# Expert-weight staging regions, late-expert splitting in halves, and the gather-slot and attention-add schedule of the fused attention and MoE kernel

A Trainium2 kernel in raw Bass, reviewed for correctness before it was run.

## The reference

~~~python
import numpy as np
import jax
import jax.numpy as jnp
def _softmax(x, axis=-1):
    return jax.nn.softmax(x, axis=axis)
def _gelu(x):
    return jax.nn.gelu(x, approximate=True)
def _silu(x):
    return jax.nn.silu(x)
def _sigmoid(x):
    return jax.nn.sigmoid(x)
def _layernorm(x, axis=-1, eps=1e-05):
    m = jnp.mean(x, axis=axis, keepdims=True)
    v = jnp.var(x, axis=axis, keepdims=True)
    return (x - m) / jnp.sqrt(v + eps)
def _scatter_add(tgt, idx, src, axis=0):
    return tgt.at[idx].add(src)
def _segment_sum(src, seg, n):
    return jax.ops.segment_sum(src, seg, n)
kernel_name = 'mk_prb_d1_jaxref_r8_723270'
def setup_inputs(seed: int=0):
    np.random.seed(seed)
    _w = jnp.asarray
    def _L0_attn_setup():
        import jax, jax.numpy as jnp
        import numpy as np
        B, N, E = (4, 512, 256)
        H_DIM = 256
        HEADS = 16
        DH = H_DIM // HEADS
        LN_EPS = 1e-05
        def _heads(t):
            b, n, _ = t.shape
            return t.reshape(b, n, HEADS, DH).transpose(0, 2, 1, 3)
        def _layernorm(x, g, b):
            mu = jnp.mean(x, axis=-1, keepdims=True)
            var = jnp.mean(jnp.square(x - mu), axis=-1, keepdims=True)
            return (x - mu) * jax.lax.rsqrt(var + LN_EPS) * g + b
        key = jax.random.key(seed)
        ks = jax.random.split(key, 10)
        s = 1.0 / np.sqrt(E)
        so = 1.0 / np.sqrt(H_DIM)
        return {'x': jax.random.normal(ks[0], (B, N, E), jnp.float32), 'Wqk': jax.random.normal(ks[1], (E, H_DIM), jnp.float32) * s, 'bqk': jnp.zeros((H_DIM,), jnp.float32), 'Wv': jax.random.normal(ks[2], (E, H_DIM), jnp.float32) * s, 'bv': jnp.zeros((H_DIM,), jnp.float32), 'Wu': jax.random.normal(ks[3], (E, H_DIM), jnp.float32) * s, 'bu': jnp.zeros((H_DIM,), jnp.float32), 'Wo': jax.random.normal(ks[4], (H_DIM, E), jnp.float32) * so, 'bo': jnp.zeros((E,), jnp.float32), 'ln_g': jnp.ones((H_DIM,), jnp.float32), 'ln_b': jnp.zeros((H_DIM,), jnp.float32)}
    _L0_attn_in = _L0_attn_setup()
    def _L0_ffn_setup():
        import jax, jax.numpy as jnp
        import numpy as np
        NUM_ACT = 2
        key = jax.random.key(seed)
        k1, k2, k3, k4, k5 = jax.random.split(key, 5)
        B, S, D, I, E = (4, 64, 256, 512, 8)
        x = jax.random.normal(k1, (B, S, D), dtype=jnp.float32)
        gate_w = jax.random.normal(k2, (E, D), dtype=jnp.float32) * 0.02
        w1 = jax.random.normal(k3, (E, I, D), dtype=jnp.float32) * 0.02
        w2 = jax.random.normal(k4, (E, D, I), dtype=jnp.float32) * 0.02
        w3 = jax.random.normal(k5, (E, I, D), dtype=jnp.float32) * 0.02
        return {'x': x, 'gate_w': gate_w, 'w1': w1, 'w2': w2, 'w3': w3}
    _L0_ffn_in = _L0_ffn_setup()
    _d = {'L0_attn_x': _L0_attn_in['x'], 'L0_attn_Wqk': _L0_attn_in['Wqk'], 'L0_attn_bqk': _L0_attn_in['bqk'], 'L0_attn_Wv': _L0_attn_in['Wv'], 'L0_attn_bv': _L0_attn_in['bv'], 'L0_attn_Wu': _L0_attn_in['Wu'], 'L0_attn_bu': _L0_attn_in['bu'], 'L0_attn_Wo': _L0_attn_in['Wo'], 'L0_attn_bo': _L0_attn_in['bo'], 'L0_attn_ln_g': _L0_attn_in['ln_g'], 'L0_attn_ln_b': _L0_attn_in['ln_b'], 'L0_ffn_gate_w': _L0_ffn_in['gate_w'], 'L0_ffn_w1': _L0_ffn_in['w1'], 'L0_ffn_w2': _L0_ffn_in['w2'], 'L0_ffn_w3': _L0_ffn_in['w3']}
    _x0 = _d['L0_attn_x']
    _d['L0_attn_x'] = jax.random.normal(jax.random.fold_in(jax.random.key(seed), 1), (2, 1024, 256), dtype=_x0.dtype)
    del _x0
    return _d
def reference(L0_attn_x, L0_attn_Wqk, L0_attn_bqk, L0_attn_Wv, L0_attn_bv, L0_attn_Wu, L0_attn_bu, L0_attn_Wo, L0_attn_bo, L0_attn_ln_g, L0_attn_ln_b, L0_ffn_gate_w, L0_ffn_w1, L0_ffn_w2, L0_ffn_w3):
    def _L0_attn_ref(x, Wqk, bqk, Wv, bv, Wu, bu, Wo, bo, ln_g, ln_b):
        import jax, jax.numpy as jnp
        import numpy as np
        B, N, E = (4, 512, 256)
        H_DIM = 256
        HEADS = 16
        DH = H_DIM // HEADS
        LN_EPS = 1e-05
        def _heads(t):
            b, n, _ = t.shape
            return t.reshape(b, n, HEADS, DH).transpose(0, 2, 1, 3)
        def _layernorm(x, g, b):
            mu = jnp.mean(x, axis=-1, keepdims=True)
            var = jnp.mean(jnp.square(x - mu), axis=-1, keepdims=True)
            return (x - mu) * jax.lax.rsqrt(var + LN_EPS) * g + b
        q = x @ Wqk + bqk
        k = x @ Wqk + bqk
        v = jax.nn.silu(x @ Wv + bv)
        u = jax.nn.silu(x @ Wu + bu)
        q = jax.nn.elu(_heads(q))
        kh = jax.nn.elu(_heads(k))
        vh = _heads(v)
        kv = jnp.einsum('bhnd,bhne->bhde', kh, vh)
        out = jnp.einsum('bhnd,bhde->bhne', q, kv)
        out = out.transpose(0, 2, 1, 3).reshape(x.shape[0], x.shape[1], H_DIM)
        out = _layernorm(out, ln_g, ln_b)
        out = u * out
        return out @ Wo + bo
    def _L0_ffn_ref(x, gate_w, w1, w2, w3):
        import jax, jax.numpy as jnp
        import numpy as np
        NUM_ACT = 2
        B, S, D = x.shape
        xt = x.reshape(-1, D)
        scores = jnp.einsum('ti,ei->te', xt, gate_w)
        probs = jax.nn.softmax(scores, axis=-1)
        expert_weights, expert_indices = jax.lax.top_k(probs, NUM_ACT)
        expert_weights = expert_weights / expert_weights.sum(axis=-1, keepdims=True)
        x1 = jax.nn.silu(jnp.einsum('ti,eoi->teo', xt, w1))
        x3 = jnp.einsum('ti,eoi->teo', xt, w3)
        expert_outs_all = jnp.einsum('teo,eio->tei', x1 * x3, w2)
        sel = jnp.take_along_axis(expert_outs_all, expert_indices[:, :, None], axis=1)
        out = jnp.einsum('tai,ta->ti', sel, expert_weights)
        return out.reshape(B, S, D)
    x = L0_attn_x
    xn = _layernorm(x, axis=-1)
    x = x + _L0_attn_ref(xn, L0_attn_Wqk, L0_attn_bqk, L0_attn_Wv, L0_attn_bv, L0_attn_Wu, L0_attn_bu, L0_attn_Wo, L0_attn_bo, L0_attn_ln_g, L0_attn_ln_b) + _L0_ffn_ref(xn, L0_ffn_gate_w, L0_ffn_w1, L0_ffn_w2, L0_ffn_w3)
    return x
_drawn_inputs = setup_inputs
def setup_inputs(seed=0):
    import zlib
    import numpy as np
    out = dict(_drawn_inputs(seed))
    spreads = {'L0_attn_bqk': (0.0, 0.1),
     'L0_attn_bv': (0.0, 0.1),
     'L0_attn_bu': (0.0, 0.1),
     'L0_attn_bo': (0.0, 0.1),
     'L0_attn_ln_g': (1.0, 0.2),
     'L0_attn_ln_b': (0.0, 0.1)}
    factors = {'L0_ffn_gate_w': 4.509, 'L0_ffn_w1': 3.966, 'L0_ffn_w2': 3.923, 'L0_ffn_w3': 3.924}
    for name, (base, spread) in spreads.items():
        noise = np.random.default_rng([zlib.crc32(name.encode()), seed]).standard_normal(out[name].shape)
        drawn = base * np.exp(spread * noise) if base else spread * noise
        out[name] = jnp.asarray(drawn.astype(out[name].dtype))
    for name, factor in factors.items():
        out[name] = (out[name] * factor).astype(out[name].dtype)
    return out
~~~

## The kernel before

This version passed the check below.

Parts that the change does not touch are left out, as marked.

~~~python
import math
from contextlib import ExitStack
import concourse.bass as bass
from concourse import mybir
F32 = mybir.dt.float32
F16 = mybir.dt.float16
I32 = mybir.dt.int32
ALU = mybir.AluOpType
ACT = mybir.ActivationFunctionType
AX = mybir.AxisListType
P = 128
D = 256
KD = D // P
TOKENS = 2048
BATCHES = 2
TT = TOKENS // P
TB = TT // BATCHES
NP = TT // 2
HD = 16
E = 8
I = 512
IC = I // P
TOPK = 2
ST = TOPK * TOKENS // P + E - 1
SPARE = 2 * P
NV = 3
WCOLS = 2 * KD * I + IC * D
W1, W3, W2 = 0, KD * I, 2 * KD * I
AC = E + 4 * D
GATE, WU, WQ, WO = 0, E, E + D, E + 3 * D
SCALE = 64.0
K_SCALE = SCALE
V_SCALE = 2.0 * SCALE
KV_SCALE = 1.0 / K_SCALE
EPS = 1e-5
BIG = 1e30
CH = 4
XM = CH + (TT - CH) // 2
DVE_TURNED = (5, 9, 13)
DVE_LO = 13
NEWTON = 3
RING = 8
GATE_SCALE = 1024.0
EARLY = 5
FEW = 4
PLACES = 16
PAIR_AT = [4 + 3 * p for p in range(NP)]
FIN_AFTER = {PAIR_AT[2 * i + 1] + 4: (2 * i, 2 * i + 2) for i in range(NP // 2)}
ROUTE_WORDS = 3 * TT * E + 2 * TOPK * TT * E + 6 * TT + TOPK * TT + E * TT + 3 * E + E * E \
    + 2 * ST * (E - 1) + 4 * ST
RSQRT_OPS = 2 + 3 * NEWTON
def build(nc, x, wattn, wexp, params, bias_rows, out):
    ctx = ExitStack()
    with ctx:
        def sb(name, shape, dt=F32):
            return ctx.enter_context(nc.sbuf_tensor(name, shape, dt))
        def psum(name):
            return ctx.enter_context(nc.psum_tensor(name, [P, 512], F32))
        def sem(name):
            return ctx.enter_context(nc.semaphore(name))
        def view(base, start, shape, dt=F32):
            n = 1
            for s in shape:
                n *= s
            words = n if dt != F16 else n // 2
            v = base[:, start:start + words]
            if dt != F32:
# ... lines 68 to 126 left out
        v32 = [view(area, 4 * D * r + 2 * D, [2, D]) for r in range(2)]
        krow = [view(area, 2048 + 1024 * i, [CH, 2 * D], F16) for i in range(2)]
        n32 = view(area, 512, [2, D])
        n16 = view(area, 1024, [2, 2 * D], F16)
        yT = view(area, 1536, [KD, 2 * P])
        z32 = view(area, 2048, [KD * 2 * P])
        z16 = view(area, 2560, [2, KD * 2 * P], F16)
        stats2 = view(area, 3584, [2, 6])
        mv2 = view(area, 3600, [2, 2])
        rstd2 = view(area, 3608, [2])
        sums16 = xrow16[:, :, :].rearrange("p t c -> p (t c)")
        stage = sums16.bitcast(F32)
        lo_hot = sums16[:, 0:TOPK * TT * P].rearrange("p (n c) -> p n c", c=P)
        rows16 = sums16[:, TOPK * TT * P:TOPK * TT * (P + NV * ST)].rearrange("p (n v s) -> p n v s", v=NV, s=ST)
        xg = [xg_all[:, r, :].rearrange("p (c i) -> p c i", i=P) for r in range(4)]
        hi_hot = xg_all[:, :, :].rearrange("p r c -> p (r c)")[:, 0:TOPK * TT * ST].rearrange(
            "p (n s) -> p n s", s=ST)
        s32 = [view(stage, I * r, [I]) for r in range(2)]
        xgr = [view(stage, I * 6 + D * r, [2 * D], F16) for r in range(FEW)]
        xgr += [view(regions, E * WCOLS + D * (4 + r), [2 * D], F16) for r in range(PLACES)]
        h16 = [view(stage, I * (2 + r), [2, I], F16) for r in range(2)]
        hT = [view(stage, I * (4 + r), [2 * IC, P], F16) for r in range(2)]
        ysb = [view(area, at, [D]) for at in (0, D, 3072, 3072 + D)]
        ysb += [view(regions, E * WCOLS + D * r, [D]) for r in range(RING - 4)]
        bank = [psum(f"bank{i}") for i in range(8)]
        ps_gate, ps_route, ps_total, ps_rows = bank[0], bank[1], bank[4], bank[0]
        ps_k, ps_v, ps_kv = (bank[2], bank[6]), (bank[3], bank[7]), bank[4:6]
        ps_x, ps_u = bank[2:4] + bank[6:8], bank[6:8]
        ps_a, ps_b = bank[0:2], bank[2:4]
        ps_y = bank[4:6]
        ps_c0, ps_c1 = bank[6], bank[7]
        xsplit = nc.dram_tensor("xsplit", [TOKENS, 2 * D], F16, kind="Internal").ap()
# ... lines 159 to 162 left out
        bias_loaded = sem("bias_loaded")
        raw_loaded = [sem(f"raw_loaded{e}") for e in range(E)]
        pool_const = sem("pool_const")
        consts_ready = sem("consts_ready")
        log_scale_set = sem("log_scale_set")
        qv_bias_loaded = sem("qv_bias_loaded")
        bias_hi = sem("bias_hi")
        bias_scaled = sem("bias_scaled")
        bias_lo = sem("bias_lo")
        warm_done = sem("warm_done")
        attn_hi = sem("attn_hi")
        attn_lo = sem("attn_lo")
        w_hi = sem("w_hi")
        w_lo = sem("w_lo")
        shift_ready = sem("shift_ready")
        st_done = sem("st_done")
        mv_done = sem("mv_done")
        rstd_done = sem("rstd_done")
        xn_ready = sem("xn_ready")
        xh_ready = sem("xh_ready")
        xl_ready = sem("xl_ready")
        xl_dve = sem("xl_dve")
        x_turned = sem("x_turned")
        xT_act = sem("xT_act")
# ... lines 187 to 196 left out
        split_stored = sem("split_stored")
        hi_hot_ready = sem("hi_hot_ready")
        rows_ready = sem("rows_ready")
        rows_done = sem("rows_done")
        row_in_ready = sem("row_in_ready")
        row_out_ready = sem("row_out_ready")
        row_gate_ready = sem("row_gate_ready")
        added_ready = sem("added_ready")
        tiles_ready = sem("tiles_ready")
        gathered = [sem(f"gathered{r}") for r in range(FEW + PLACES)]
        k_done = sem("k_done")
        v_done = sem("v_done")
        exps_ready = sem("exps_ready")
        kv32_ready = sem("kv32_ready")
        kh_ready = sem("kh_ready")
        kl_ready = sem("kl_ready")
        kT_done = [sem(f"kT_done{i}") for i in range(2)]
        kv_mm = sem("kv_mm")
        kvm_ready = sem("kvm_ready")
        kv_hi = sem("kv_hi")
        kv_ready = sem("kv_ready")
        xg_loaded = [sem(f"xg_loaded{r}") for r in range(4)]
        hT_done = [sem(f"hT_done{r}") for r in range(2)]
        a_done = sem("a_done")
# ... lines 221 to 247 left out
        def wait(eng, semaphore, value):
            if not (isinstance(value, int) and value <= 0):
                eng.wait_ge(semaphore, value)
        def fin(p):
            return uT[:, p * KD * 2 * P:(p + 1) * KD * 2 * P]
        x_tiles = x.rearrange("(t p) d -> p t d", p=P)
        out_pairs = out[0:TOKENS, :].rearrange("(i j p) d -> p i j d", j=2, p=P)
        split_tiles = xsplit.rearrange("(t p) c -> p t c", p=P)
        def place(t):
            return t % FEW if t < 2 * FEW else FEW + t % PLACES
        def visit(t):
            return t // FEW if t < 2 * FEW else (t - 2 * FEW) // PLACES
        def phase(t, back):
            return PAIR_AT.index(t - back) if t - back in PAIR_AT else None
        block = ctx.enter_context(nc.Block())
        @block.sync
        def _(sp):
            sp.dma_start(view(area, 0, [CH, D]), x_tiles[:, 0:CH, :]).then_inc(x_first, 16)
            sp.dma_start(qv_bias[:], bias_rows[0:2 * D].partition_broadcast(2)).then_inc(qv_bias_loaded, 16)
            sp.dma_start(view(area, CH * D, [XM - CH, D]), x_tiles[:, CH:XM, :]).then_inc(x_mid, 16)
            sp.dma_start(view(area, XM * D, [TT - XM, D]), x_tiles[:, XM:TT, :]).then_inc(x_last, 16)
            sp.dma_start(attn32, wattn).then_inc(attn_loaded, 16)
            sp.dma_start(par[:], params).then_inc(bias_loaded, 16)
            sp.dma_start(o_bias[:], bias_rows[2 * D:3 * D].partition_broadcast(P)).then_inc(bias_loaded, 16)
            def load_expert(e):
                sp.dma_start(regions[:, (e + 2) * WCOLS:(e + 3) * WCOLS], wexp[e]).then_inc(raw_loaded[e], 16)
            def store_split(c):
                last = CH * (c + 1)
                sp.wait_ge(xl_ready, min(last, DVE_LO))
                if last > DVE_LO:
                    sp.wait_ge(xl_dve, last - DVE_LO)
                sp.dma_start(split_tiles[:, CH * c:last, :], xrow16[:, CH * c:last, :]).then_inc(split_stored, 16)
            load_expert(0)
            load_expert(1)
            for c in range(TT // CH):
                store_split(c)
                load_expert(2 + c)
            load_expert(E - 2)
            sp.wait_ge(attn_lo, 1 + KD)
            load_expert(E - 1)
            def transpose_k(g):
                sp.wait_ge(kl_ready, 2 * (g + 1))
                sp.dma_start_transpose(kT[:, CH * g:CH * (g + 1), :, :].rearrange("p t c i -> p (t c) i"),
                                       krow[g % 2][:, :, :].rearrange("p t d -> p (t d)")).then_inc(kT_done[g % 2], 16)
            def load_x(t):
                sp.wait_ge(gathered[place(t)], 16 * (visit(t) + 1))
                wait(sp, b_done, t - 3)
                sp.dma_start_transpose(xg[t % 4], xgr[place(t)]).then_inc(xg_loaded[t % 4], 16)
            def turn_h(t):
                sp.wait_ge(hl_ready, t + 1)
                wait(sp, y_done, t - 1)
                sp.dma_start_transpose(hT[t % 2], h16[t % 2][:, :, :].rearrange("p h i -> p (h i)")
                                       ).then_inc(hT_done[t % 2], 16)
            for t in range(3):
                load_x(t)
# ... lines 303 to 308 left out
            for i in range(2):
                sp.wait_ge(y_added[i], 16 * (1 + (ST + 1 - i) // 2))
            sp.wait_ge(fin_added, 16 * NP)
        @block.gpsimd
        def _(pool):
# ... lines 314 to 333 left out
            g.iota(row_no[:], pattern=[[0, 1]], base=0, channel_multiplier=1,
                   allow_small_or_imprecise_dtypes=True).then_inc(pool_const, 1)
            pool.wait_ge(pool_const, 13)
            g.affine_select(out=ident[:], in_=ident[:], compare_op=ALU.not_equal, fill=1.0, base=0,
                            pattern=[[-1, P]], channel_multiplier=1).then_inc(pool_const, 1)
# ... lines 339 to 345 left out
            g.memset(step128[:, 0:1], -1.0).then_inc(pool_const, 1)
            pool.wait_ge(pool_const, 18)
            g.affine_select(out=blocks, in_=blocks, compare_op=ALU.is_ge, fill=0.0, base=HD - 1,
                            pattern=[[HD, P // HD], [0, HD]], channel_multiplier=-1).then_inc(consts_ready, 1)
            pool.wait_ge(qv_bias_loaded, 16)
            g.tensor_scalar(qv_bias[:, 0:D], qv_bias[:, 0:D], SCALE, SCALE, ALU.mult, ALU.add
                            ).then_inc(bias_scaled, 1)
            g.tensor_scalar(qv_bias[:, D:2 * D], qv_bias[:, D:2 * D], SCALE, None, ALU.mult
                            ).then_inc(bias_scaled, 1)
            for t in range(DVE_LO):
                pool.wait_ge(xh_ready, t + 1)
                g.tensor_tensor(xrow16[:, t, D:2 * D], xn32[:, t, :], xrow16[:, t, 0:D],
                                ALU.subtract).then_inc(xl_ready, 1)
            pool.wait_ge(bias_hi, 1)
            g.tensor_scalar(qv_bias32, qv_bias16[:], row_no[:, 0:1], None, ALU.mult).then_inc(bias_lo, 1)
            pool.wait_ge(bias_lo, 1)
            g.tensor_tensor(qv_bias16[:], qv_bias, qv_bias32, ALU.subtract).then_inc(bias_lo, 1)
            pool.wait_ge(split_stored, 16 * (TT // CH))
            pool.wait_ge(row_in_ready, 1)
            def gather(t):
                if FEW <= t < 2 * FEW:
                    pool.wait_ge(xg_loaded[t % 4], 16)
                if t == 2 * FEW:
                    pool.wait_ge(w_lo, E)
                if t >= 2 * FEW + PLACES:
                    pool.wait_ge(xg_loaded[t % 4], 16 * ((t - PLACES) // 4 + 1))
                g.indirect_dma_start(xgr[place(t)], None, xsplit,
                                     bass.IndirectOffsetOnAxis(ap=row_in[:, t:t + 1], axis=0)
                                     ).then_inc(gathered[place(t)], 16)
            for t in range(FEW):
                gather(t)
            g.dma_start(out[0:TOKENS, :].rearrange("(p t) d -> p (t d)", p=P),
                        x.rearrange("(p t) d -> p (t d)", p=P)).then_inc(y_added[0], 16)
            g.dma_start(out[TOKENS:TOKENS + SPARE, :], x[0:SPARE, :]).then_inc(y_added[1], 16)
            for t in range(FEW, 2 * FEW):
                gather(t)
            def added_first(t, i):
                return pool.value_load(added_before[0:1, i, t:t + 1], min_val=16, max_val=16 * (ST + 1))
            def add_expert(t):
                pool.wait_ge(y_ready, t + 1)
                for i in range(2):
                    pool.wait_ge(y_added[i], added_first(t, i))
                    pool.sem_inc(held, 1)
                pool.wait_ge(y_added[t % 2], 16 * (1 + t // 2))
                g.indirect_dma_start(out, bass.IndirectOffsetOnAxis(ap=row_out[:, t:t + 1], axis=0),
                                     ysb[t % RING], None, compute_op=ALU.add).then_inc(y_added[t % 2], 16)
            def add_attention(p0, p1, n):
                for i in range(2):
                    pool.wait_ge(y_added[i], 16 * (1 + (n + 1 - i) // 2))
                for p in range(p0, p1):
                    pool.wait_ge(fin_ready, p + 1)
                    g.dma_start(out_pairs[:, p, :, :], fin(p).rearrange("p (j d) -> p j d", d=D),
                                accum_op=ALU.add).then_inc(fin_added, 16)
                for t in range(2 * FEW + PLACES + 3 * p0, min(ST, 2 * FEW + PLACES + 3 * p1)):
                    gather(t)
                pool.wait_ge(fin_added, 16 * p1)
            pool.wait_ge(added_ready, 1)
            pool.wait_ge(row_out_ready, 1)
            for t in range(ST):
                if t in FIN_AFTER:
                    add_attention(*FIN_AFTER[t], t)
                for later in range(2 * FEW + 2 * (t - 2), 2 * FEW + 2 * (t - 1)):
                    if 2 * FEW <= later < 2 * FEW + PLACES:
                        gather(later)
                add_expert(t)
        @block.scalar
        def _(act):
            a = nc.scalar
            act.wait_ge(log_scale_set, 1)
            a.activation(warm[:], log_scale[:], ACT.Exp).then_inc(warm_done, 1)
            act.wait_ge(bias_scaled, 2)
            a.activation(qv_bias16[:], qv_bias, ACT.Copy).then_inc(bias_hi, 1)
            def x_hi(t):
                act.wait_ge(xn_ready, t + 1)
                a.activation(xrow16[:, t, 0:D], xn32[:, t, :], ACT.Copy).then_inc(xh_ready, 1)
            def xT_out(t):
                act.wait_ge(x_turned, t + 1)
                a.activation(xT[:, t, :, :].rearrange("p c i -> p (c i)"), ps_x[t % CH][:],
                             ACT.Copy).then_inc(xT_act, 1)
            act.wait_ge(shift_ready, 1)
            for t in range(CH):
                a.activation(xn32[:, t, :], view(area, t * D, [D]), ACT.Identity, bias=shift[:, t:t + 1],
                             scale=rstd[:, t:t + 1]).then_inc(xn_ready, 1)
                x_hi(t)
            for t in range(CH):
                xT_out(t)
            act.wait_ge(attn_loaded, 16)
            a.activation(wa16[:, 0, :], attn32, ACT.Copy, scale=SCALE).then_inc(attn_hi, 1)
            x_hi(CH)
            x_hi(CH + 1)
            x_hi(CH + 2)
            for t in range(CH, TT):
                for more in (2 * t - 1, 2 * t):
                    if more < TT:
                        x_hi(more)
                if t not in DVE_TURNED:
                    xT_out(t)
            def raw(e):
                return regions[:, (e + 2) * WCOLS:(e + 3) * WCOLS]
            def hi(e):
                act.wait_ge(raw_loaded[e], 16)
                a.activation(w16[:, e, 0, :], raw(e), ACT.Copy, scale=SCALE).then_inc(w_hi, 1)
            act.wait_ge(bias_lo, 2)
            hi(0)
            act.wait_ge(gap_ready, 1)
            a.activation(gate2[:], gap_in[:], ACT.Exp, scale=1.0 / SCALE).then_inc(gexp_ready, 1)
            def exps(p):
                if p >= 2:
                    act.wait_ge(kl_ready, p - 1)
                    act.wait_ge(kv_mm, p - 1)
                act.wait_ge(k_done, p + 1)
                a.activation(k32[p % 2].rearrange("p j d -> p (j d)"), ps_k[p % 2][:], ACT.Exp,
                             bias=log_scale[:, 0:1], scale=1.0 / SCALE).then_inc(exps_ready, 1)
                act.wait_ge(v_done, p + 1)
                a.activation(v32[p % 2].rearrange("p j d -> p (j d)"), ps_v[p % 2][:], ACT.Tanh, scale=0.5 / SCALE
                             ).then_inc(exps_ready, 1)
            def k_pair(p):
                return krow[p // 2 % 2][:, 2 * (p % 2):2 * (p % 2) + 2, :]
            def halves(p):
                if p == 4 or p == 6:
# ... lines 466 to 469 left out
                act.wait_ge(kv32_ready, 2 * (p + 1))
                a.activation(k_pair(p)[:, :, 0:D], k32[p % 2], ACT.Copy, bias=-SCALE).then_inc(kh_ready, 1)
                a.activation(k32[p % 2], k32[p % 2], ACT.Copy, bias=-SCALE).then_inc(kh_ready, 1)
            def kv_halves(b):
                act.wait_ge(kvm_ready, 2 * (b + 1))
                a.activation(kv16[:, b, 0, :], kvm[:, :, :].rearrange("p c d -> p (c d)"), ACT.Copy
                             ).then_inc(kv_hi, 1)
            def u_out(p):
# ... lines 478 to 480 left out
                for c in range(KD):
                    a.activation(uT[:, (p * KD + c) * 2 * P:(p * KD + c + 1) * 2 * P],
                                 ps_u[p % 2][:, c * 2 * P:(c + 1) * 2 * P], ACT.Identity,
                                 bias=par[:, 0, c:c + 1], scale=1.0 / SCALE).then_inc(uT_ready, 1)
            exps(0)
            hi(1)
            for p in range(4):
                u_out(p)
            halves(0)
            for p in range(4, NP):
                u_out(p)
            exps(1)
            exps(2)
            halves(1)
            act.wait_ge(w_lo, 1)
            hi(2)
            exps(3)
            halves(2)
            act.wait_ge(w_lo, 2)
            hi(3)
            exps(4)
            halves(3)
            exps(5)
            kv_halves(0)
            halves(4)
            act.wait_ge(w_lo, 3)
            hi(4)
            exps(6)
            halves(5)
            exps(7)
            halves(6)
            halves(7)
            a.activation(warm[:], log_scale[:], ACT.Silu).then_inc(warm_done, 1)
            kv_halves(1)
            def silu(t):
                act.wait_ge(a_done, t + 1)
                wait(act, hl_ready, t - 1)
                a.activation(s32[t % 2], ps_a[t % 2][:], ACT.Silu, scale=1.0 / SCALE).then_inc(s_ready, 1)
            def h_hi(t):
                act.wait_ge(h_ready, t + 1)
                wait(act, hT_done[t % 2], 16 * (t // 2))
                a.activation(h16[t % 2][:, 0, :], s32[t % 2], ACT.Copy).then_inc(hh_ready, 1)
            def y_out(t):
                act.wait_ge(y_done, t + 1)
                if t == 0:
                    act.wait_ge(row_gate_ready, 1)
                    for i in range(2):
                        act.wait_ge(kT_done[i], 8 * (TT // CH))
                if t == 4:
                    act.wait_ge(w_lo, 7)
                if t >= RING:
                    act.wait_ge(y_added[t % 2], 16 * (2 + (t - RING) // 2))
                a.activation(ysb[t % RING], ps_y[t % 2][:, 0:D], ACT.Copy, scale=row_gate[:, t:t + 1]
                             ).then_inc(y_ready, 1)
            def u_gates(p):
                if p == 0:
                    act.wait_ge(uT_ready, KD * NP)
                a.activation(fin(p), fin(p), ACT.Silu).then_inc(gates_ready, 1)
            def n_hi(p):
# ... lines 540 to 543 left out
                wait(act, nT_done, p)
                a.activation(n16[:, :, 0:D], n32, ACT.Copy).then_inc(nh_ready, 1)
            def y_norm(p):
                act.wait_ge(nT_done, p + 1)
                wait(act, z_ready, p)
                for c in range(KD):
                    a.activation(yT[:, c, :], ps_c0[:, c * 2 * P:(c + 1) * 2 * P], ACT.Identity,
                                 bias=par[:, 2, c:c + 1], scale=par[:, 1, c:c + 1]).then_inc(yT_ready, 1)
            def z_hi(p):
                act.wait_ge(z_ready, p + 1)
                wait(act, f_done, p)
                a.activation(z16[:, 0, :], z32, ACT.Copy).then_inc(zh_ready, 1)
            for t in range(ST + 2):
                if t < E - EARLY:
                    act.wait_ge(w_lo, EARLY - 1 + t)
                    hi(EARLY + t)
                if phase(t, 2) is not None:
                    y_norm(phase(t, 2))
                if t < ST:
                    silu(t)
                if phase(t, 1) is not None:
                    u_gates(phase(t, 1))
                if phase(t, 2) is not None:
                    z_hi(phase(t, 2))
                if t < ST:
                    h_hi(t)
                if phase(t, 0) is not None:
                    n_hi(phase(t, 0))
                if t >= 2:
                    y_out(t - 2)
        @block.vector
        def _(dve):
            v = nc.vector
            v.memset(log_scale[:], math.log(SCALE) - 1.0).then_inc(log_scale_set, 1)
            def rsqrt(y, var, ve, sq, eps, done, call):
                n = [RSQRT_OPS * call]
                def link(instruction):
                    n[0] = n[0] + 1
                    instruction.then_inc(done, 1)
                    dve.wait_ge(done, n[0])
                link(v.tensor_scalar(ve, var, eps, None, ALU.add))
                link(v.tensor_scalar(y.bitcast(I32), ve.bitcast(I32), -0.5, float(0x5f3759df),
                                     ALU.mult, ALU.add))
                for _ in range(NEWTON):
                    link(v.tensor_tensor(sq, y, y, ALU.mult))
                    link(v.scalar_tensor_tensor(sq, sq, -0.5, ve, ALU.mult, ALU.mult))
                    link(v.scalar_tensor_tensor(y, sq, 1.5, y, ALU.add, ALU.mult))
            def norm(t0, n, call):
                for t in range(t0, t0 + n):
                    if t == CH:
# ... lines 594 to 597 left out
                for t in range(t0, t0 + n):
                    dve.wait_ge(st_done, t + 1)
                    v.bn_aggr(mv[:, t, :], stats[:, t, :]).then_inc(mv_done, 1)
                dve.wait_ge(mv_done, t0 + n)
                rsqrt(rstd[:, t0:t0 + n], mv[:, t0:t0 + n, 1:2].rearrange("p t a -> p (t a)"),
                      newton[:, 0, t0:t0 + n], newton[:, 1, t0:t0 + n], EPS, rstd_done, call)
                v.scalar_tensor_tensor(shift[:, t0:t0 + n], mv[:, t0:t0 + n, 0:1].rearrange("p t a -> p (t a)"),
                                       -1.0, rstd[:, t0:t0 + n], ALU.mult, ALU.mult).then_inc(shift_ready, 1)
            def rows(t0, n):
                for t in range(t0, t0 + n):
                    v.tensor_scalar(xn32[:, t, :], area[:, t * D:(t + 1) * D], rstd[:, t:t + 1], shift[:, t:t + 1],
                                    ALU.mult, ALU.add).then_inc(xn_ready, 1)
            def attn_part(chunks, c0, c1):
                def cols(u):
                    return u.rearrange("p (k c) -> p k c", c=AC)[:, chunks, c0:c1]
                v.scalar_tensor_tensor(cols(wa16[:, 1, :]), cols(attn32), SCALE, cols(wa16[:, 0, :]),
                                       ALU.mult, ALU.subtract).then_inc(attn_lo, 1)
            def x_lo_dve(t):
                dve.wait_ge(xh_ready, t + 1)
                v.tensor_tensor(xrow16[:, t, D:2 * D], xn32[:, t, :], xrow16[:, t, 0:D],
                                ALU.subtract).then_inc(xl_dve, 1)
            def xT_out_dve(t):
                dve.wait_ge(x_turned, t + 1)
# ... lines 621 to 628 left out
            dve.wait_ge(attn_hi, 1)
            attn_part(slice(0, KD), 0, E)
            for n in range(TT - DVE_LO):
                xT_out_dve(DVE_TURNED[n])
                x_lo_dve(DVE_LO + n)
                if n < KD:
                    attn_part(slice(n, n + 1), E, AC)
            def expert_lo(e):
                dve.wait_ge(w_hi, e + 1)
                v.scalar_tensor_tensor(w16[:, e, 1, :], regions[:, (e + 2) * WCOLS:(e + 3) * WCOLS], SCALE,
                                       w16[:, e, 0, :], ALU.mult, ALU.subtract).then_inc(w_lo, 1)
            def k_map(p):
                dve.wait_ge(exps_ready, 2 * p + 1)
                k = k32[p % 2].rearrange("p j d -> p (j d)")
                v.scalar_tensor_tensor(k, k, SCALE, ps_k[p % 2][:], ALU.min, ALU.max).then_inc(kv32_ready, 1)
            def v_map(p):
                dve.wait_ge(exps_ready, 2 * p + 2)
                vals = v32[p % 2].rearrange("p j d -> p (j d)")
                v.scalar_tensor_tensor(vals, vals, 1.0, ps_v[p % 2][:], ALU.add, ALU.mult).then_inc(kv32_ready, 1)
            def maps(p):
                k_map(p)
                v_map(p)
            def k_lo(p):
                half = krow[p // 2 % 2][:, 2 * (p % 2):2 * (p % 2) + 2, :]
                dve.wait_ge(kh_ready, 2 * (p + 1))
                v.tensor_tensor(half[:, :, D:2 * D], k32[p % 2], half[:, :, 0:D], ALU.subtract).then_inc(kl_ready, 1)
            at = [TT * D - ROUTE_WORDS]
            def tmp(shape):
# ... lines 657 to 693 left out
            chain(v.tensor_reduce(second, sc2, AX.X, ALU.max))
            v.tensor_tensor(gap_in[:], second, first, ALU.subtract).then_inc(gap_ready, 1)
            chain(v.tensor_tensor(hit2, sc2, per_tile(second), ALU.is_equal))
            chain(v.tensor_tensor(pick, hit2, per_expert(rev[:]), ALU.mult))
# ... lines 698 to 761 left out
            def kv_blocks(b):
                dve.wait_ge(kv_mm, NP // BATCHES * (b + 1))
                if b > 0:
                    dve.wait_ge(kv_ready, b)
# ... lines 766 to 768 left out
            def kv_lo(b):
                dve.wait_ge(kv_hi, b + 1)
                v.tensor_tensor(kv16[:, b, 1, :], kvm[:, :, :].rearrange("p c d -> p (c d)"),
                                kv16[:, b, 0, :], ALU.subtract).then_inc(kv_ready, 1)
            expert_lo(0)
            maps(1)
# ... lines 775 to 781 left out
            k_lo(2)
            expert_lo(2)
            maps(4)
            k_lo(3)
            expert_lo(3)
            kv_blocks(0)
            maps(5)
            k_lo(4)
            kv_lo(0)
            maps(6)
            k_lo(5)
            expert_lo(4)
            maps(7)
            k_lo(6)
            k_lo(7)
            kv_blocks(1)
            kv_lo(1)
            def h_mul(t):
                dve.wait_ge(b_done, t + 1)
                dve.wait_ge(s_ready, t + 1)
                wait(dve, hh_ready, t - 1)
                v.scalar_tensor_tensor(s32[t % 2], ps_b[t % 2][:], 1.0 / SCALE, s32[t % 2],
                                       ALU.mult, ALU.mult).then_inc(h_ready, 1)
            def h_lo(t):
                dve.wait_ge(hh_ready, t + 1)
                v.tensor_tensor(h16[t % 2][:, 1, :], s32[t % 2], h16[t % 2][:, 0, :], ALU.subtract
                                ).then_inc(hl_ready, 1)
            def center(p):
# ... lines 810 to 821 left out
            def n_rows(p):
                wait(dve, nl_ready, p)
                for j in range(2):
                    v.tensor_scalar(n32[:, j, :], ps_c1[:, j * D:(j + 1) * D], mv2[:, j, 0:1],
                                    rstd2[:, j:j + 1], ALU.subtract, ALU.mult).then_inc(n_ready, 1)
            def n_lo(p):
                dve.wait_ge(nh_ready, p + 1)
# ... lines 829 to 836 left out
            def z_lo(p):
                dve.wait_ge(zh_ready, p + 1)
                v.tensor_tensor(z16[:, 1, :], z32, z16[:, 0, :], ALU.subtract).then_inc(zl_ready, 1)
            def finish(p):
                dve.wait_ge(f_done, p + 1)
                v.scalar_tensor_tensor(fin(p).rearrange("p (j d) -> p j d", d=D),
                                       ps_c0[:, :].rearrange("p (j d) -> p j d", d=D), 1.0 / SCALE,
                                       o_bias[:].unsqueeze(1).broadcast_to([P, 2, D]),
                                       ALU.mult, ALU.add).then_inc(fin_ready, 1)
            for t in range(ST):
# ... lines 847 to 851 left out
                if phase(t, 0) is not None:
                    n_rows(phase(t, 0))
                h_lo(t)
                if phase(t, 0) is not None:
                    n_lo(phase(t, 0))
                if phase(t, 2) is not None:
                    z_lo(phase(t, 2))
                if phase(t, 3) is not None:
                    finish(phase(t, 3))
                if t < E - EARLY:
                    expert_lo(EARLY + t)
        @block.tensor
        def _(pe):
            mm = nc.tensor.matmul
            PASSES = ((0, 0), (0, 1), (1, 0))
            def turn_x(t):
                if t < DVE_LO:
                    pe.wait_ge(xl_ready, t + 1)
                else:
                    pe.wait_ge(xl_dve, t + 1 - DVE_LO)
                if t >= CH:
# ... lines 873 to 891 left out
            for t in range(TT):
                turn_x(t)
                if t == CH + 2:
                    pe.wait_ge(attn_lo, 1)
                if t >= CH + 2:
                    score(t - CH - 2)
            for t in range(TT - CH - 2, TT):
                score(t)
            def project_pair(p, bank_, bias, col, done):
                wait(pe, kv32_ready, 2 * (p - 1))
                mm(bank_[:], ones[0:2, :], bias.unsqueeze(1).broadcast_to([2, 2, D]), start=True, stop=False)
                for j in range(2):
                    for k in range(KD):
                        for n, (w, d) in enumerate(PASSES):
                            last = mm(bank_[:, j * D:(j + 1) * D], xT[:, 2 * p + j, KD * d + k, :],
                                      wa16[:, w, k * AC + col:k * AC + col + D],
                                      start=False, stop=(j == 1 and k == KD - 1 and n == 2))
                last.then_inc(done, 1)
            def kv_proj(p):
                project_pair(p, ps_k[p % 2], qv_bias16[:, 0:D], WQ, k_done)
                project_pair(p, ps_v[p % 2], qv_bias16[:, D:2 * D], WQ + D, v_done)
            pe.wait_ge(attn_lo, 1 + KD)
            pe.wait_ge(bias_lo, 2)
            kv_proj(0)
# ... lines 916 to 949 left out
            def invert():
# ... lines 951 to 955 left out
                last.then_inc(rows_done, 1)
            for p in range(NP):
                u_proj(p)
            pe.wait_ge(uT_ready, 2 * NP)
            kv_proj(1)
            for p in range(NP):
                if p + 2 < NP:
                    kv_proj(p + 2)
                if p == 0:
                    invert()
                kv(p)
            def expert_of(t):
                return pe.value_load(tile_expert[0:1, t:t + 1], min_val=0, max_val=E - 1)
            def hidden(t):
                if t < E:
                    pe.wait_ge(w_lo, t + 1)
                e = expert_of(t)
                pe.wait_ge(xg_loaded[t % 4], 16 * (t // 4 + 1))
                for bank_, col, done, taken in ((ps_a[t % 2], W1, a_done, s_ready), (ps_b[t % 2], W3, b_done, h_ready)):
                    wait(pe, taken, t - 1)
                    for k in range(KD):
                        at = col + k * I
                        for n, (w, d) in enumerate(PASSES):
                            last = mm(bank_[:], xg[t % 4][:, KD * d + k, :],
                                      w16[:, bass.ds(e, 1), w, at:at + I].rearrange("p a c -> p (a c)"),
                                      start=(k == 0 and n == 0), stop=(k == KD - 1 and n == 2))
                    last.then_inc(done, 1)
            def down(t):
                e = expert_of(t)
# ... lines 985 to 1028 left out
            pe.wait_ge(tiles_ready, 1)
            pe.wait_ge(uT_ready, 2 * NP)
            for t in range(ST + 2):
                if phase(t, 0) is not None:
# ... lines 1033 to 1041 left out
def kernel(**inputs):
# ... lines 1043 to 1062 left out
    args = [nc.dram_tensor(n, a.shape, mybir.dt.from_np(a.dtype), kind="ExternalInput").ap()
            for n, a in arrays.items()]
    out = nc.dram_tensor("out", (TOKENS + SPARE, D), F32, kind="ExternalOutput").ap()
# ... lines 1066 to 1069 left out
~~~

## The change

The change frees one staging region early, so that twelve token-row gathers can be issued ahead of the expert loop, with eight more slots opened once the last raw weights are consumed. Raw expert weights move to a `RAW` table of regions. Experts 5 to 7 are split into high and low fp16 parts in half-width pieces, to spread that work over the first loop trips. The attention results are added in three groups instead of four, and the remaining gathers are issued around those groups.

~~~diff
--- before.py
+++ after.py
@@ -41,12 +41,16 @@
 NEWTON = 3
 RING = 8
 GATE_SCALE = 1024.0
 EARLY = 5
+HALF = WCOLS // 2
+RAW = (E, E + 1) + tuple(range(3, E)) + (E,)
 FEW = 4
-PLACES = 16
+MANY = 12
+MORE = 8
+PLACES = FEW + MANY + MORE
 PAIR_AT = [4 + 3 * p for p in range(NP)]
-FIN_AFTER = {PAIR_AT[2 * i + 1] + 4: (2 * i, 2 * i + 2) for i in range(NP // 2)}
+GROUPS = {PAIR_AT[2] + 3: (0, 3, 20, 28), PAIR_AT[5] + 3: (3, 6, 28, 36), PAIR_AT[7] + 3: (6, 8, 36, ST)}
 ROUTE_WORDS = 3 * TT * E + 2 * TOPK * TT * E + 6 * TT + TOPK * TT + E * TT + 3 * E + E * E \
     + 2 * ST * (E - 1) + 4 * ST
 RSQRT_OPS = 2 + 3 * NEWTON
 def build(nc, x, wattn, wexp, params, bias_rows, out):
@@ -142,9 +146,10 @@
         hi_hot = xg_all[:, :, :].rearrange("p r c -> p (r c)")[:, 0:TOPK * TT * ST].rearrange(
             "p (n s) -> p n s", s=ST)
         s32 = [view(stage, I * r, [I]) for r in range(2)]
         xgr = [view(stage, I * 6 + D * r, [2 * D], F16) for r in range(FEW)]
-        xgr += [view(regions, E * WCOLS + D * (4 + r), [2 * D], F16) for r in range(PLACES)]
+        xgr += [view(regions, (E + 1) * WCOLS + D * r, [2 * D], F16) for r in range(MANY)]
+        xgr += [view(regions, E * WCOLS + D * (4 + r), [2 * D], F16) for r in range(MORE)]
         h16 = [view(stage, I * (2 + r), [2, I], F16) for r in range(2)]
         hT = [view(stage, I * (4 + r), [2 * IC, P], F16) for r in range(2)]
         ysb = [view(area, at, [D]) for at in (0, D, 3072, 3072 + D)]
         ysb += [view(regions, E * WCOLS + D * r, [D]) for r in range(RING - 4)]
@@ -173,8 +178,10 @@
         attn_hi = sem("attn_hi")
         attn_lo = sem("attn_lo")
         w_hi = sem("w_hi")
         w_lo = sem("w_lo")
+        late_hi = sem("late_hi")
+        late_lo = sem("late_lo")
         shift_ready = sem("shift_ready")
         st_done = sem("st_done")
         mv_done = sem("mv_done")
         rstd_done = sem("rstd_done")
@@ -202,9 +209,9 @@
         row_out_ready = sem("row_out_ready")
         row_gate_ready = sem("row_gate_ready")
         added_ready = sem("added_ready")
         tiles_ready = sem("tiles_ready")
-        gathered = [sem(f"gathered{r}") for r in range(FEW + PLACES)]
+        gathered = [sem(f"gathered{r}") for r in range(PLACES)]
         k_done = sem("k_done")
         v_done = sem("v_done")
         exps_ready = sem("exps_ready")
         kv32_ready = sem("kv32_ready")
@@ -253,11 +260,11 @@
         x_tiles = x.rearrange("(t p) d -> p t d", p=P)
         out_pairs = out[0:TOKENS, :].rearrange("(i j p) d -> p i j d", j=2, p=P)
         split_tiles = xsplit.rearrange("(t p) c -> p t c", p=P)
         def place(t):
-            return t % FEW if t < 2 * FEW else FEW + t % PLACES
-        def visit(t):
-            return t // FEW if t < 2 * FEW else (t - 2 * FEW) // PLACES
+            return t if t < PLACES else FEW + t - PLACES
+        def raw(e):
+            return regions[:, RAW[e] * WCOLS:(RAW[e] + 1) * WCOLS]
         def phase(t, back):
             return PAIR_AT.index(t - back) if t - back in PAIR_AT else None
         block = ctx.enter_context(nc.Block())
         @block.sync
@@ -269,29 +276,35 @@
             sp.dma_start(attn32, wattn).then_inc(attn_loaded, 16)
             sp.dma_start(par[:], params).then_inc(bias_loaded, 16)
             sp.dma_start(o_bias[:], bias_rows[2 * D:3 * D].partition_broadcast(P)).then_inc(bias_loaded, 16)
             def load_expert(e):
-                sp.dma_start(regions[:, (e + 2) * WCOLS:(e + 3) * WCOLS], wexp[e]).then_inc(raw_loaded[e], 16)
+                sp.dma_start(raw(e), wexp[e]).then_inc(raw_loaded[e], 16)
             def store_split(c):
                 last = CH * (c + 1)
                 sp.wait_ge(xl_ready, min(last, DVE_LO))
                 if last > DVE_LO:
                     sp.wait_ge(xl_dve, last - DVE_LO)
                 sp.dma_start(split_tiles[:, CH * c:last, :], xrow16[:, CH * c:last, :]).then_inc(split_stored, 16)
             load_expert(0)
+            load_expert(2)
+            store_split(0)
+            load_expert(3)
+            store_split(1)
+            load_expert(4)
+            store_split(2)
+            sp.wait_ge(attn_lo, 1 + KD)
             load_expert(1)
-            for c in range(TT // CH):
-                store_split(c)
-                load_expert(2 + c)
-            load_expert(E - 2)
-            sp.wait_ge(attn_lo, 1 + KD)
-            load_expert(E - 1)
+            store_split(3)
+            load_expert(5)
+            load_expert(6)
+            sp.wait_ge(w_lo, 1)
+            load_expert(7)
             def transpose_k(g):
                 sp.wait_ge(kl_ready, 2 * (g + 1))
                 sp.dma_start_transpose(kT[:, CH * g:CH * (g + 1), :, :].rearrange("p t c i -> p (t c) i"),
                                        krow[g % 2][:, :, :].rearrange("p t d -> p (t d)")).then_inc(kT_done[g % 2], 16)
             def load_x(t):
-                sp.wait_ge(gathered[place(t)], 16 * (visit(t) + 1))
+                sp.wait_ge(gathered[place(t)], 16 * (1 + t // PLACES))
                 wait(sp, b_done, t - 3)
                 sp.dma_start_transpose(xg[t % 4], xgr[place(t)]).then_inc(xg_loaded[t % 4], 16)
             def turn_h(t):
                 sp.wait_ge(hl_ready, t + 1)
@@ -362,23 +375,24 @@
             g.tensor_tensor(qv_bias16[:], qv_bias, qv_bias32, ALU.subtract).then_inc(bias_lo, 1)
             pool.wait_ge(split_stored, 16 * (TT // CH))
             pool.wait_ge(row_in_ready, 1)
             def gather(t):
-                if FEW <= t < 2 * FEW:
-                    pool.wait_ge(xg_loaded[t % 4], 16)
-                if t == 2 * FEW:
-                    pool.wait_ge(w_lo, E)
-                if t >= 2 * FEW + PLACES:
-                    pool.wait_ge(xg_loaded[t % 4], 16 * ((t - PLACES) // 4 + 1))
+                if t == FEW:
+                    pool.wait_ge(w_lo, 2)
+                if t == FEW + MANY:
+                    pool.wait_ge(late_lo, 2 * (E - EARLY))
+                if t >= PLACES:
+                    done = t - PLACES + FEW
+                    pool.wait_ge(xg_loaded[done % 4], 16 * (done // 4 + 1))
                 g.indirect_dma_start(xgr[place(t)], None, xsplit,
                                      bass.IndirectOffsetOnAxis(ap=row_in[:, t:t + 1], axis=0)
                                      ).then_inc(gathered[place(t)], 16)
             for t in range(FEW):
                 gather(t)
             g.dma_start(out[0:TOKENS, :].rearrange("(p t) d -> p (t d)", p=P),
                         x.rearrange("(p t) d -> p (t d)", p=P)).then_inc(y_added[0], 16)
             g.dma_start(out[TOKENS:TOKENS + SPARE, :], x[0:SPARE, :]).then_inc(y_added[1], 16)
-            for t in range(FEW, 2 * FEW):
+            for t in range(FEW, FEW + MANY):
                 gather(t)
             def added_first(t, i):
                 return pool.value_load(added_before[0:1, i, t:t + 1], min_val=16, max_val=16 * (ST + 1))
             def add_expert(t):
@@ -388,26 +402,27 @@
                     pool.sem_inc(held, 1)
                 pool.wait_ge(y_added[t % 2], 16 * (1 + t // 2))
                 g.indirect_dma_start(out, bass.IndirectOffsetOnAxis(ap=row_out[:, t:t + 1], axis=0),
                                      ysb[t % RING], None, compute_op=ALU.add).then_inc(y_added[t % 2], 16)
-            def add_attention(p0, p1, n):
+            def add_attention(n, p0, p1, t0, t1):
+                for t in range(t0, t0 + 2):
+                    gather(t)
                 for i in range(2):
                     pool.wait_ge(y_added[i], 16 * (1 + (n + 1 - i) // 2))
                 for p in range(p0, p1):
                     pool.wait_ge(fin_ready, p + 1)
                     g.dma_start(out_pairs[:, p, :, :], fin(p).rearrange("p (j d) -> p j d", d=D),
                                 accum_op=ALU.add).then_inc(fin_added, 16)
-                for t in range(2 * FEW + PLACES + 3 * p0, min(ST, 2 * FEW + PLACES + 3 * p1)):
+                for t in range(t0 + 2, t1):
                     gather(t)
                 pool.wait_ge(fin_added, 16 * p1)
             pool.wait_ge(added_ready, 1)
             pool.wait_ge(row_out_ready, 1)
             for t in range(ST):
-                if t in FIN_AFTER:
-                    add_attention(*FIN_AFTER[t], t)
-                for later in range(2 * FEW + 2 * (t - 2), 2 * FEW + 2 * (t - 1)):
-                    if 2 * FEW <= later < 2 * FEW + PLACES:
-                        gather(later)
+                if t in GROUPS:
+                    add_attention(t, *GROUPS[t])
+                if 8 <= t < 12:
+                    gather(t + 8)
                 add_expert(t)
         @block.scalar
         def _(act):
             a = nc.scalar
@@ -439,13 +454,19 @@
                     if more < TT:
                         x_hi(more)
                 if t not in DVE_TURNED:
                     xT_out(t)
-            def raw(e):
-                return regions[:, (e + 2) * WCOLS:(e + 3) * WCOLS]
             def hi(e):
                 act.wait_ge(raw_loaded[e], 16)
                 a.activation(w16[:, e, 0, :], raw(e), ACT.Copy, scale=SCALE).then_inc(w_hi, 1)
+            def hi_half(n):
+                e, part = EARLY + n // 2, slice(HALF * (n % 2), HALF * (n % 2 + 1))
+                if n == 0:
+                    act.wait_ge(w_lo, EARLY)
+                elif n % 2 == 0:
+                    act.wait_ge(late_lo, n)
+                act.wait_ge(raw_loaded[e], 16)
+                a.activation(w16[:, e, 0, part], raw(e)[:, part], ACT.Copy, scale=SCALE).then_inc(late_hi, 1)
             act.wait_ge(bias_lo, 2)
             hi(0)
             act.wait_ge(gap_ready, 1)
             a.activation(gate2[:], gap_in[:], ACT.Exp, scale=1.0 / SCALE).then_inc(gexp_ready, 1)
@@ -491,26 +512,27 @@
                 u_out(p)
             exps(1)
             exps(2)
             halves(1)
-            act.wait_ge(w_lo, 1)
+            act.wait_ge(w_lo, 2)
             hi(2)
             exps(3)
             halves(2)
-            act.wait_ge(w_lo, 2)
+            act.wait_ge(w_lo, 3)
             hi(3)
             exps(4)
             halves(3)
             exps(5)
             kv_halves(0)
             halves(4)
-            act.wait_ge(w_lo, 3)
+            act.wait_ge(w_lo, 4)
             hi(4)
             exps(6)
             halves(5)
             exps(7)
             halves(6)
             halves(7)
+            hi_half(0)
             a.activation(warm[:], log_scale[:], ACT.Silu).then_inc(warm_done, 1)
             kv_halves(1)
             def silu(t):
                 act.wait_ge(a_done, t + 1)
@@ -526,9 +548,9 @@
                     act.wait_ge(row_gate_ready, 1)
                     for i in range(2):
                         act.wait_ge(kT_done[i], 8 * (TT // CH))
                 if t == 4:
-                    act.wait_ge(w_lo, 7)
+                    act.wait_ge(late_lo, 2 * (E - EARLY))
                 if t >= RING:
                     act.wait_ge(y_added[t % 2], 16 * (2 + (t - RING) // 2))
                 a.activation(ysb[t % RING], ps_y[t % 2][:, 0:D], ACT.Copy, scale=row_gate[:, t:t + 1]
                              ).then_inc(y_ready, 1)
@@ -553,11 +575,8 @@
                 act.wait_ge(z_ready, p + 1)
                 wait(act, f_done, p)
                 a.activation(z16[:, 0, :], z32, ACT.Copy).then_inc(zh_ready, 1)
             for t in range(ST + 2):
-                if t < E - EARLY:
-                    act.wait_ge(w_lo, EARLY - 1 + t)
-                    hi(EARLY + t)
                 if phase(t, 2) is not None:
                     y_norm(phase(t, 2))
                 if t < ST:
                     silu(t)
@@ -566,8 +585,10 @@
                 if phase(t, 2) is not None:
                     z_hi(phase(t, 2))
                 if t < ST:
                     h_hi(t)
+                if t + 1 < 2 * (E - EARLY):
+                    hi_half(t + 1)
                 if phase(t, 0) is not None:
                     n_hi(phase(t, 0))
                 if t >= 2:
                     y_out(t - 2)
@@ -634,10 +655,15 @@
                 if n < KD:
                     attn_part(slice(n, n + 1), E, AC)
             def expert_lo(e):
                 dve.wait_ge(w_hi, e + 1)
-                v.scalar_tensor_tensor(w16[:, e, 1, :], regions[:, (e + 2) * WCOLS:(e + 3) * WCOLS], SCALE,
+                v.scalar_tensor_tensor(w16[:, e, 1, :], raw(e), SCALE,
                                        w16[:, e, 0, :], ALU.mult, ALU.subtract).then_inc(w_lo, 1)
+            def expert_lo_half(n):
+                e, part = EARLY + n // 2, slice(HALF * (n % 2), HALF * (n % 2 + 1))
+                dve.wait_ge(late_hi, n + 1)
+                v.scalar_tensor_tensor(w16[:, e, 1, part], raw(e)[:, part], SCALE,
+                                       w16[:, e, 0, part], ALU.mult, ALU.subtract).then_inc(late_lo, 1)
             def k_map(p):
                 dve.wait_ge(exps_ready, 2 * p + 1)
                 k = k32[p % 2].rearrange("p j d -> p (j d)")
                 v.scalar_tensor_tensor(k, k, SCALE, ps_k[p % 2][:], ALU.min, ALU.max).then_inc(kv32_ready, 1)
@@ -795,8 +821,9 @@
             k_lo(6)
             k_lo(7)
             kv_blocks(1)
             kv_lo(1)
+            expert_lo_half(0)
             def h_mul(t):
                 dve.wait_ge(b_done, t + 1)
                 dve.wait_ge(s_ready, t + 1)
                 wait(dve, hh_ready, t - 1)
@@ -857,10 +884,10 @@
                 if phase(t, 2) is not None:
                     z_lo(phase(t, 2))
                 if phase(t, 3) is not None:
                     finish(phase(t, 3))
-                if t < E - EARLY:
-                    expert_lo(EARLY + t)
+                if t + 1 < 2 * (E - EARLY):
+                    expert_lo_half(t + 1)
         @block.tensor
         def _(pe):
             mm = nc.tensor.matmul
             PASSES = ((0, 0), (0, 1), (1, 0))
@@ -966,10 +993,12 @@
                 kv(p)
             def expert_of(t):
                 return pe.value_load(tile_expert[0:1, t:t + 1], min_val=0, max_val=E - 1)
             def hidden(t):
-                if t < E:
+                if t < EARLY:
                     pe.wait_ge(w_lo, t + 1)
+                elif t < E:
+                    pe.wait_ge(late_lo, 2 * (t + 1 - EARLY))
                 e = expert_of(t)
                 pe.wait_ge(xg_loaded[t % 4], 16 * (t // 4 + 1))
                 for bank_, col, done, taken in ((ps_a[t % 2], W1, a_done, s_ready), (ps_b[t % 2], W3, b_done, h_ready)):
                     wait(pe, taken, t - 1)
~~~

## The check

The check is the build for the chip, then a run in the instruction-level simulator with its race detector on. The run must end, and the outputs must be finite and agree with the reference within bounds. The ways it can end:

A. it passes
B. a data race: two accesses to the same memory (SBUF, PSUM or DRAM) that nothing orders, a PSUM bank conflict among them
C. a semaphore race: a wait that different increments can meet, or an increment or clear that is not ordered with a wait and can change what the wait sees
D. deadlock or hang: instructions wait on each other for ever, whether the build finds the cycle, the simulator stops, or the run times out
E. NaN or inf turns up in an output or on the way
F. wrong values: finite, but they differ from the reference by more than the check allows
G. a read of memory that was never written or still holds another tile's data, or an access out of bounds
H. the build refuses the kernel: no space, an operand or instruction that the hardware rules do not allow, or a check of the builder such as low-precision accumulation
I. the chip stops the program with an error

## The review, before the run

Numbers: ST = 39, WCOLS = 3072, HALF = 1536, and PAIR_AT = 4, 7, ..., 25. `RAW` = (8, 9, 3, 4, 5, 6, 7, 8), and expert e's split fills region e.

**Regions, write after read.**
- `hi(3)` and `hi(4)` overwrite raw(2) and raw(3), and wait for `w_lo` 3 and 4.
- `hi_half(0)` overwrites raw(4) after `act.wait_ge(w_lo, EARLY)`.
- `hi_half(2)` and `hi_half(4)` overwrite raw(5) and raw(6) after `late_lo` 2 and 4, when both halves have been read.
- Region 2 holds no raw weights now, so the wait before `hi(2)` is only conservative.
- Region 8 goes raw(0), raw(7), then `ysb[4:8]` (words 0 to 1023) and gather places 16 to 23 (1024 to 3071). The gates are `sp.wait_ge(w_lo, 1)`, then `late_lo` 6 on both ACT and Pool.
- Region 9 goes attn32, raw(1), then places 4 to 15, exactly 3072 words. The gates are `attn_lo` 3 and `w_lo` 2. `expert_lo(1)` waits on `w_hi`, so `w_lo` 2 covers the ACT read too.
- Region 8 is now loaded at the start. The old code loaded it after `store_split(3)`. attn32's location is elided, but the old `attn_lo` wait stood directly before the region 9 load, and its 2064 words fit there. xn32 (4096 words) and attn32 would not both fit in regions 8 and 9.

**Counts.**
- `w_lo` now ends at 5, and every visible wait on it is at most 5.
- `late_hi` and `late_lo` reach 6: n = 0 before the loop, n = 1 to 5 at t = 0 to 4. `hidden(5..7)` waits for 2, 4 and 6.
- SP loads experts 0, 2, 3, 4, 1, 5, 6, 7, each once, and still issues four split stores.

**Gather slots.** Places 0 to 23 serve tiles 0 to 23. Tile t ≥ 24 uses place t − 20, last used by tile t − 20, which is `done`. The wait on `xg_loaded[done % 4]` for `16 * (done // 4 + 1)` names that tile's load. `load_x` expects 16, or 32 from t = 24, which matches. Gathers issued are 0–3, 4–15, 16–19 at t = 8–11, then 20–27, 28–35 and 36–38. None is missing or repeated.

**Progress.**
- Before t = 13, Pool needs y of tile 12, with lookahead to about tile 16; tiles up to 19 are gathered.
- Inside the t = 13 group, tiles 20 and 21 go out first. `fin_ready` 3 needs DVE trip 13, and the y ring can run to tile 20.
- The t = 22 and t = 28 groups have similar slack: tiles up to 29 and 37 are gathered before their `fin_ready` waits.
- In the late split, ACT trip 1 waits for DVE trip 0, and trip 3 for trip 2. `hidden(7)` waits for DVE trip 4, which needs no later PE tile.

**Output adds.** At n = 13 the waits cover seven even and six odd adds; at n = 22, eleven each; at n = 28, fourteen each. Each group waits for `16 * p1`, so later expert adds cannot overlap an attention accumulate. The groups cover all eight pairs, matching SP's final wait.

**Least trusted place.** ACT now waits for `w_lo` 2 before `hi(2)`, hence before `exps(3)`. If the elided DVE lines put `expert_lo(1)` after `maps(3)`, the two engines would block each other. The visible order `k_lo(2)`, `expert_lo(2)`, `maps(4)`, `k_lo(3)`, `expert_lo(3)` points to `k_lo(1)`, `expert_lo(1)`, `maps(3)`, which is free of a cycle. The next two waits, 3 and 4, follow from visible lines: `expert_lo(2)` needs only `hi(2)` and `halves(2)`, and `expert_lo(3)` needs only `hi(3)` and `halves(3)`.

SP's wait for `w_lo` 1 needs raw(0), already issued, and no later SP transfer.

**Numerics and shapes.** The split arithmetic is unchanged. The halves tile all 3072 columns. The highest view ends at 10 · WCOLS, the extent used before. Six semaphores are added, within the 256 on the core, of which some are reserved. Every place is gathered before it is transposed.

Chances: A 0.80, B 0.07, C 0.02, D 0.06, E 0.01, F 0.02, G 0.01, H 0.01, I 0.00.

Forecast: A

## The result

The version passed the check. It also gave the right result on a Trainium2 chip.

## Why

The risk in this change is reuse: ten regions of 3072 words hold raw weights, split weights, gathered rows and `ysb` in turn. The run with its race detector found nothing unordered. The visible lines explain most of that.

**Raw weights overwritten by split weights.** Expert e's split fills region e, and `RAW` puts raw(2) to raw(6) in regions 3 to 7. `hi(3)` now waits for `w_lo` 3 and `hi(4)` for `w_lo` 4, each one more than before. `hi_half(0)` comes after `act.wait_ge(w_lo, EARLY)`. `hi_half(2)` and `hi_half(4)` come after `act.wait_ge(late_lo, n)` with n = 2 and 4, when both halves of raw(5) and raw(6) have been read. Keeping the old value 2 before `hi(3)` would let ACT write region 3 before DVE had read raw(2) (not run).

**Counts.** `w_lo` now stops at 5, because `expert_lo` runs only for experts 0 to 4. Each old wait above 5 had to move: `hidden` for tiles 5 to 7, `pool.wait_ge(w_lo, E)`, `act.wait_ge(w_lo, 7)` and, at t = 2, the ACT loop's `act.wait_ge(w_lo, EARLY - 1 + t)`. All now use `late_lo`, which reaches 6: one before the loop and five from trips 0 to 4. One left behind would never be met (not run).

**Regions 8 and 9.** Raw(7) replaces raw(0) after `sp.wait_ge(w_lo, 1)`. Gathers 4 to 15 fill region 9 exactly (12 × 256 words) after `pool.wait_ge(w_lo, 2)`, so both readers of raw(1) are done. In region 8, `ysb` takes words 0 to 1023 and places 16 to 23 take 1024 to 3071. Both are opened by `late_lo` 6.

**Gather slots.** From tile 24 on, tile t reuses the place of tile t − 20. The wait takes `done = t - PLACES + FEW` and asks for `16 * (done // 4 + 1)`. Since 20 is a multiple of 4, `t % 4` would pick the same semaphore. The old count form, `(t - PLACES) // 4 + 1`, would ask for one load too few: 16 instead of 32 at tile 24, so that wait would no longer cover tile 4's transpose. It would not race here: Pool has by then passed `add_expert(4)`, whose wait for `y_ready` 5 comes after `hidden(4)` and so after that transpose (not run).

**Progress.** In ACT's order, `hi(2)` follows `halves(1)` and precedes `exps(3)`, and it now waits for `w_lo` 2. In DVE's order, `expert_lo(1)` lies in lines left out. If `maps(3)` stood before it, DVE would wait there for `exps(3)` while ACT, before `exps(3)`, waited for `expert_lo(1)`. The run ended, so that order is not the one in the code. The later waits can be read directly. DVE's `expert_lo(3)` precedes `kv_blocks(0)`, which ACT's `kv_halves(0)` needs before `hi(4)`. DVE's `expert_lo(4)` precedes `maps(7)`, which `halves(7)` needs before `hi_half(0)`.

**Output adds.** Before the group at trip 13, Pool waits for seven even and six odd expert adds. At 22 it waits for eleven of each and at 28 for fourteen of each. It leaves a group only after `pool.wait_ge(fin_added, 16 * p1)`. The Trainium skill's page "DMA: Bandwidth & Descriptors" says that an accumulate can lose another write to the same bytes in between; these waits keep the two kinds of add apart.

**Not settled by the text.** Raw(0) now enters region 8 at the start, where the old code loaded that region only after the fourth `store_split`. The placement of `xn32` and `attn32` is left out. The clean run implies the region was free; the printed lines do not prove it. No run with a wait removed is shown.

## On a chip

This version also gave the right result on a Trainium2 chip, so what stays open is timings and routing inputs that neither run met. The Trainium skill's page "DMA: Bandwidth & Descriptors" says that DMAs through the same engine are not ordered and that only the full semaphore count shows landed data, so safety at other timings rests on the waits in the code.

## The review in hindsight

The forecast was right. The deciding steps were the counted ones: `w_lo` 3 before `hi(3)`, where the old count would have raced, and `late_lo` reaching 6, with `hidden(5..7)` asking for 2, 4 and 6, where the old `w_lo` counts would have hung (neither run). The reuse distance of 20 tiles was also matched correctly against the `done` wait, though Pool's earlier `y_ready` waits order that reuse as well.

The review also found a progress question that the visible lines could not close, `expert_lo(1)` against `maps(3)`, and named the order that would block. It inferred the safe order from the pattern of later lines; the run confirmed that no cycle exists.

One argument was weaker than it looked: "xn32 (4096 words) and attn32 would not both fit in regions 8 and 9." The sum is right (6160 words against 6144), but it excludes only the case where both lie wholly there. The old code loaded regions 7 and 8 after the fourth `store_split`, which would also fit an `xn32` across those two. The early load of raw(0) was therefore not closed by that step; the clean run closed it.

## What to carry to other kernels

When a buffer map is permuted, list each region's tenants in order and check that the next tenant's wait covers every reader of the previous one; counts that were right under the old map can be off by one. When some increments move to a new semaphore, recompute the old one's final value and look for every wait above it. When a load moves earlier, find what used to occupy its target, since the old position may have been the only thing ordering the two.
